# A change to a kernel

A Trainium2 kernel in raw Bass. Each change is traced through the code before it is run; then its result is given, and at the end why.

## The inputs

From the reference program:

~~~python
kernel_name = 'mk_metaformer_d2_conv_nchw2048_r4_c9b098'
~~~

The reference program's inputs, by name, type and shape:

~~~text
x: float32 [16, 512, 16, 12]
L0_conv_A: float32 [512, 512]
L0_conv_W1_t: float32 [8192, 10]
L0_conv_W2_t: float32 [10, 8192]
L0_conv_W1_c: float32 [6144, 10]
L0_conv_W2_c: float32 [10, 6144]
L0_conv_W1_s: float32 [192, 10]
L0_conv_W2_s: float32 [10, 192]
L0_conv_W_gcn: float32 [16, 16]
L0_conv_tcn_w: float32 [16, 16, 1, 3]
L0_conv_tcn_b: float32 [16]
L0_conv_res_w: float32 [16, 16, 1, 1]
L0_conv_res_b: float32 [16]
L0_conv_ln_g: float32 [16]
L0_conv_ln_b: float32 [16]
L0_ffn_Wr: float32 [8, 512]
L0_ffn_Wg: float32 [8, 352, 512]
L0_ffn_Wu: float32 [8, 352, 512]
L0_ffn_Wd: float32 [8, 512, 352]
L1_conv_A: float32 [512, 512]
L1_conv_W1_t: float32 [8192, 10]
L1_conv_W2_t: float32 [10, 8192]
L1_conv_W1_c: float32 [6144, 10]
L1_conv_W2_c: float32 [10, 6144]
L1_conv_W1_s: float32 [192, 10]
L1_conv_W2_s: float32 [10, 192]
L1_conv_W_gcn: float32 [16, 16]
L1_conv_tcn_w: float32 [16, 16, 1, 3]
L1_conv_tcn_b: float32 [16]
L1_conv_res_w: float32 [16, 16, 1, 1]
L1_conv_res_b: float32 [16]
L1_conv_ln_g: float32 [16]
L1_conv_ln_b: float32 [16]
L1_ffn_w_up: float32 [1024, 512]
L1_ffn_w_down: float32 [512, 1024]
~~~

## The kernel

This version passes the check below. Parts that the changes do not touch are left out, as marked.

~~~python
from contextlib import ExitStack
import numpy as np
import concourse.bass as bass
from concourse import mybir
F32 = mybir.dt.float32
F32R = mybir.dt.float32r
BF16 = mybir.dt.bfloat16
I32 = mybir.dt.int32
U32 = mybir.dt.uint32
ALU = mybir.AluOpType
ACT = mybir.ActivationFunctionType
AX = mybir.AxisListType.X
B, N, C, T = 16, 512, 16, 12
CT = C * T
O = 16
RANK = 10
VROW = 32
PROJ = 32
KR = 3 * RANK
NPROJ = VROW + KR
P = 128
NK = N // P
HALF = CT // 2
TH = T // 2
# ... lines 25 to 28 left out
TOKENS = B * CT
CAP = int(1.25 * (TOKENS * 2 / E))
SLOTS = E * CAP
ST = 120
EST = CAP // ST
# ... lines 34 to 51 left out
class Chain:
    def __init__(self, eng, sem):
        self.eng, self.sem, self.base, self.k = eng, sem, 0, 0
    def begin(self, base):
        self.base, self.k = base, 0
    def __call__(self, ins):
        self.k += 1
        ins.then_inc(self.sem, 1)
        self.eng.wait_ge(self.sem, self.base + self.k)
# ... lines 61 to 78 left out
class Constants:
    def __init__(self, nc, s, d, gate_rows):
        self.nc, self.s = nc, s
        (self.ident_in, self.loaded) = s.sems("consts", "ident_in loaded")
        self.pairs = [
            (s.tmask[:, :, :, :], d["k_tmask"]),
# ... lines 85 to 97 left out
    def landed(self, sp):
        sp.wait_ge(self.loaded, 16 * len(self.pairs))
# ... lines 100 to 104 left out
        self.nc.vector.memset(self.s.ones[:, :], 1.0)
def conv_loads(eng, s, d, L, loaded):
    p = lambda n: d[f"L{L}_conv_{n}"]
    wgT, tw, rwT, bias2 = staged(s)
    loads = [
        (wgT, p("W_gcn")), (tw, p("tcn_w")), (rwT, p("res_w")),
# ... lines 111 to 118 stand in the diff
    ]
# ... lines 120 to 172 stand in the diff
def own_time(s, n):
    return s.tmask[:, 0, 1, 0:TH].unsqueeze(2).to_broadcast([HALF, TH, n])
def turns(eng, turn):
    turn(-2, 0, -1, second=False, third=False)
    turn(-1, 1, -1, third=False)
    with eng.Fori(0, B // 2 - 1) as i:
# ... lines 179 to 183 left out
def node_stats(nc, s, step, q, eps):
    even, odd = s.bst[0:HALF, :, 1:3], s.bst[0:HALF, :, 4:6]
    nc.vector.tensor_tensor(s.mv[0:HALF, q, :, :], even, odd, ALU.add)
    step(nc.vector.tensor_tensor(s.dm[0:HALF, :], s.bst[0:HALF, :, 1], s.bst[0:HALF, :, 4], ALU.subtract))
    step(nc.vector.scalar_tensor_tensor(out=s.dm[0:HALF, :], in0=s.dm[0:HALF, :], scalar=0.25,
                                        in1=s.dm[0:HALF, :], op0=ALU.mult, op1=ALU.mult))
    step(nc.vector.scalar_tensor_tensor(out=s.dm[0:HALF, :], in0=s.mv[0:HALF, q, :, 1], scalar=1.0 / N,
                                        in1=s.dm[0:HALF, :], op0=ALU.mult, op1=ALU.add))
    return nc.vector.tensor_scalar(s.vt[0:HALF, q, :], s.dm[0:HALF, :], eps, None, ALU.add)
# ... lines 193 to 196 left out
def since(eng, sem, n):
    if n > 0:
        eng.wait_ge(sem, n)
def stats_of(nc, s, step, rows, q, eps):
    nc.vector.bn_stats(s.bst[0:HALF, 0, :], rows[0])
    step(nc.vector.bn_stats(s.bst[0:HALF, 1, :], rows[1]))
    nc.vector.bn_aggr(s.mv[0:HALF, q, 0, :], s.bst[0:HALF, 0, :])
    step(nc.vector.bn_aggr(s.mv[0:HALF, q, 1, :], s.bst[0:HALF, 1, :]))
    return nc.vector.tensor_scalar(s.vt[0:HALF, q, :], s.mv[0:HALF, q, :, 1], eps, None, ALU.add)
# ... lines 206 to 214 left out
def normalise(nc, s, tag, src, eps, xn_rows, keep=None, prefetch=None, consts=None, tail=None):
    route = keep is not None
    D = 2 if route else 3
    with ExitStack() as ctx:
        (xa_in, sent, kept, slab_turned, stats_done, var_done, rstd_done, shift_done, xn_done, xn_turned,
         nodes_sb, logits_done, raw_done) = s.sems(
            tag,
            "xa_in*4 sent*4 kept*3 slab_turned stats_done var_done rstd_done shift_done xn_done "
            "xn_turned nodes_sb logits_done raw_done")
# ... lines 224 to 227 left out
        psx = [ctx.enter_context(nc.psum_tensor(f"{tag}_psx{q}", [P, 2, 512], F32)) for q in range(D)]
        psa = ctx.enter_context(nc.psum_tensor(f"{tag}_psa", [P, 2, 512], F32))
        psl = ctx.enter_context(nc.psum_tensor(f"{tag}_psl", [P, 512], F32)) if route else None
        with nc.Block() as block:
            @block.sync
            def _(sp):
                def load(b):
                    since(sp, slab_turned, b - 3)
                    sp.dma_start(xa[b % 4][:, :, :], src[b]).then_inc(xa_in[b % 4], 16)
                if consts:
                    consts.first(sp)
                load(0)
                load(1)
                if consts:
# ... lines 242 to 250 stand in the diff
                    if b + 4 < B:
                        load(b + 4)
                for z in range(4):
                    sp.wait_ge(sent[z], B // 4 * 32)
                if consts:
                    consts.landed(sp)
            @block.tensor
            def _(pe):
                if consts:
                    consts.identity(pe)
                def turn_slab(b):
                    pe.wait_ge(xa_in[b % 4], (b // 4 + 1) * 16)
                    since(pe, xn_done, b - D + 1)
                    if route:
                        since(pe, raw_done, b - D + 1)
                    for h in range(2):
                        for k in range(NK):
                            last = nc.tensor.transpose(psx[b % D][0:HALF, h, P * k:P * k + P],
                                                       xa[b % 4][:, k, HALF * h:HALF * h + HALF], s.ident[:, :])
                    last.then_inc(slab_turned, 1)
                def logits(b):
                    pe.wait_ge(nodes_sb, b + 1)
# ... lines 273 to 278 left out
                def turn_back(b):
                    pe.wait_ge(xn_done, b + 1)
                    since(pe, nodes_sb, b)
                    for k in range(NK):
                        for h in range(2):
                            c0 = CT * (k % 2) + HALF * h
                            last = nc.tensor.transpose(psa[:, k // 2, c0:c0 + HALF], xn[b % 4][h][:, P * k:P * k + P],
                                                       s.ident[0:HALF, 0:HALF])
                    last.then_inc(xn_turned, 1)
# ... lines 288 to 295 stand in the diff
                        turn_back(b)
                        since(pe, nodes_sb, b)
                        if b > 0:
                            logits(b - 1)
                    else:
# ... lines 301 to 306 left out
            def _(dve):
                step = Chain(dve, stats_done)
                if consts:
                    consts.fill()
                def copy_nodes(b):
                    dve.wait_ge(xn_turned, b + 1)
                    since(dve, logits_done, b - 1)
                    nc.vector.tensor_copy(na[b % 2][:, :, :].rearrange("p (a k) x -> p a (k x)", a=2),
                                          psa[:, :, 0:2 * CT]).then_inc(nodes_sb, 1)
# ... lines 316 to 318 left out
                def statistics(b):
                    dve.wait_ge(slab_turned, b + 1)
                    stats_of(nc, s, step, [psx[b % D][0:HALF, h, :] for h in range(2)], b % 2,
                             eps).then_inc(var_done, 1)
                for b in range(B + 2):
                    if route and 0 <= b - 2 < B:
                        copy_nodes(b - 2)
                    if 0 <= b - 1 < B:
# ... lines 327 to 336 stand in the diff
            @block.gpsimd
            def _(pool):
                for b in range(B):
                    pool.wait_ge(var_done, b + 1)
                    since(pool, xn_done, b - 1)
                    root(nc, s, b % 2).then_inc(rstd_done, 1)
                if tail:
                    tail.gpsimd()
            @block.scalar
            def _(act):
                def keep_raw(b):
                    act.wait_ge(var_done, b + 1)
                    since(act, kept[b % 3], b // 3 * 32)
                    for h in range(2):
                        last = nc.scalar.activation(raw[b % 3][h], psx[b % D][0:HALF, h, :], ACT.Copy)
                    last.then_inc(raw_done, 1)
                def apply_norm(b):
                    act.wait_ge(shift_done, b + 1)
                    since(act, xn_turned, b - 3)
                    since(act, sent[b % 4], b // 4 * 32)
                    for h in range(2):
                        last = nc.scalar.activation(xn[b % 4][h], psx[b % D][0:HALF, h, :], ACT.Identity,
                                                    bias=s.nm[0:HALF, b % 2, h:h + 1], scale=s.rs[0:HALF, b % 2, h:h + 1])
                    last.then_inc(xn_done, 1)
                def copy_nodes(b):
                    act.wait_ge(xn_turned, b + 1)
                    nc.scalar.activation(
                        s.shared[:, b * (NK * CT):(b + 1) * (NK * CT)].rearrange("p (a x) -> p a x", a=2),
                        psa[:, :, 0:2 * CT], ACT.Copy).then_inc(nodes_sb, 1)
# ... lines 366 to 380 left out
def small_attention(nc, s, tag, chan, clear=False, ternary=None):
    W, X = (C, T) if chan else (T, C)
    n_all, n_half = B * W, HB * W
    w = s.wc if chan else s.wt
    scale = 1.0 / float(np.sqrt(np.float32(N * X)))
    xa = s.shared[:, 0:B * NK * CT].rearrange("p (b k x w) -> p b k x w", b=B, k=NK, w=W)
    mask = s.maskc if chan else s.maskt
    with ExitStack() as ctx:
        (proj_done, proj_sb, chosen, uv_done, score_done, chain_done, expd, probs, turned, turned_sb, folded) = s.sems(
# ... lines 390 to 398 left out
        with nc.Block() as block:
            @block.sync
            def _(sp):
                if ternary:
                    ternary.loads(sp)
                if clear:
                    s.sems.clear_retired(sp)
            @block.tensor
            def _(pe):
                for x in range(X):
                    for k in range(NK):
                        last = nc.tensor.matmul(psp[PROJ * k:PROJ * k + PROJ, 0:n_all], w[:, k, x, :],
# ... lines 411 to 418 left out
                for g in range(2):
                    cols = slice(g * n_half, (g + 1) * n_half)
                    nc.tensor.matmul(pss[g][0:n_half, 0:n_half], s.su[0:RANK, cols], s.sv[0:RANK, cols],
# ... lines 422 to 447 left out
            def _(dve):
                step = Chain(dve, chain_done)
                dve.wait_ge(chosen, 2)
                nc.vector.tensor_copy(s.sv[0:RANK, 0:n_all], psf[1][0:RANK, 0:n_all]).then_inc(uv_done, 1)
                for g in range(2):
                    dve.wait_ge(score_done, g + 1)
                    step(nc.vector.scalar_tensor_tensor(out=s.st[0:n_half, g, 0:n_half], in0=pss[g][0:n_half, 0:n_half],
                                                        scalar=scale, in1=mask[0:n_half, 0:n_half],
                                                        op0=ALU.mult, op1=ALU.add))
# ... lines 457 to 463 left out
                for g in range(2):
# ... lines 465 to 468 left out
                    dve.wait_ge(folded, g + 1)
                    if chan:
                        nc.vector.tensor_copy(s.rc[0:HALF, n_half * g:n_half * g + n_half], psf[g][0:HALF, 0:n_half])
                        nc.vector.tensor_copy(s.rct[0:HALF, n_half * g:n_half * g + n_half],
                                              psf[g][0:HALF, 256:256 + n_half])
# ... lines 474 to 484 stand in the diff
        with nc.Block() as block:
            @block.sync
# ... lines 487 to 496 stand in the diff
                def big_matrix(b):
                    if b >= 2:
                        dve.wait_ge(mixed, ready(b - 2))
                    for h in range(2):
                        last = nc.vector.tensor_tensor(
                            big[b % 2][0:HALF, h, :].rearrange("p (c t) -> p c t", t=T),
                            s.rct[0:HALF, b * C:b * C + C].unsqueeze(2).to_broadcast([HALF, C, T]),
                            s.tmask[:, h, 1, :].unsqueeze(1).to_broadcast([HALF, C, T]), ALU.mult)
                    last.then_inc(big_done, 1)
                if ternary:
                    big_matrix(0)
                    big_matrix(1)
                    ternary.begin(dve)
                    for b in range(2, HB):
                        big_matrix(b)
                        for c in range(3 * b - 6, min(3 * b - 3, 16)):
                            last = ternary.magnitude(c)
                    ternary.step(last)
                    big_matrix(HB)
                    big_matrix(HB + 1)
                    ternary.scales(dve, psq)
                    for b in range(HB + 2, B):
                        big_matrix(b)
                        ternary.round(range(2 * (b - HB - 2), 2 * (b - HB - 2) + 2))
                    for c in range(12, 16, 2):
                        ternary.round(range(c, c + 2))
# ... lines 523 to 526 left out
            def _(pe):
                pe.sem_inc(mixed, LEAD)
                def mix(b, z, i):
                    pe.wait_ge(xn_in[z], dma_ready(i))
                    pe.wait_ge(big_done, ready(b))
                    pe.wait_ge(out_done, free(b, 2))
                    for k in range(NK):
                        for h in range(2):
                            last = nc.tensor.matmul(psm[z % 2][:, k // 2, CT * (k % 2):CT * (k % 2) + CT],
                                                    xnT[z][0:HALF, h, P * k:P * k + P], big[z % 2][0:HALF, h, :],
                                                    start=(h == 0), stop=(h == 1))
                    last.then_inc(mixed, 1)
                with pe.Fori(0, B // 8) as i:
                    for z in range(4):
                        mix(i * 4 + z, z, i)
                if ternary:
                    ternary.across(pe, psq)
                with pe.Fori(B // 8, B // 4) as i:
                    for z in range(4):
                        mix(i * 4 + z, z, i)
            @block.scalar
            def _(act):
                act.sem_inc(out_done, LEAD)
                with act.Fori(0, B // 4) as i:
                    for z in range(4):
                        b = i * 4 + z
                        act.wait_ge(mixed, ready(b))
                        nc.scalar.activation(
                            s.shared[:, bass.ds(b * (NK * CT), NK * CT)].rearrange("p (a x) -> p a x", a=2),
                            psm[z % 2][:, :, 0:2 * CT], ACT.Copy).then_inc(out_done, 1)
CENTRE_STEPS, NORM_STEPS = 3, 6
def graph_conv(nc, s, tag, xn_rows, x_in, x_out, prefetch=None):
    with ExitStack() as ctx:
        (xn_in, xr_in, sent, kron_done, kw_done, kw_sb, uv_done, uv_high, uv_sb, z_done, z_sb,
         score_done, nmax_done, expd, probs, probs_turned, probs_turned_sb, y_done, relu_done, stats_done,
         recip_done, sq_done,
         guess_done, newton_done, rstd_done, scaled, out_done, base_done, gained) = s.sems(
            tag,
            "xn_in*2 xr_in*2 sent*2 kron_done kw_done kw_sb uv_done uv_high uv_sb z_done z_sb "
            "score_done nmax_done expd probs probs_turned probs_turned_sb y_done relu_done stats_done "
            "recip_done sq_done "
            "guess_done newton_done rstd_done scaled out_done base_done gained")
        xnT, xr, kron, kw = [s.xnT0, s.xnT1], [s.xr0, s.xr1], [s.k0, s.k1], [s.kw0, s.kw1]
        u, v, z, y, dv, sq = [s.u0, s.u1], [s.v0, s.v1], [s.z0, s.z1], [s.y0, s.y1], [s.d0, s.d1], s.sqr
# ... lines 571 to 576 left out
        oct_ = lambda t: t[:, :, :].rearrange("p k (t o) -> p (k t) o", o=O)
        flat = lambda t: t[:, :, :].rearrange("p k t -> p (k t)")
        lanes = lambda t: flat(t).unsqueeze(2).to_broadcast([P, NK * T, O])
        gain = lambda t: t[:, :].unsqueeze(1).to_broadcast([P, T, O])
        with nc.Block() as block:
            @block.sync
            def _(sp):
                for q in range(2):
                    sp.sem_inc(xn_in[q], 16)
                    sp.sem_inc(xr_in[q], 16)
                    sp.sem_inc(sent[q], 16)
                def load(b, q):
                    sp.wait_ge(y_done, free(b, 2))
                    sp.dma_start(xnT[q][0:HALF, :, :], xn_rows[b]).then_inc(xn_in[q], 16)
                def load_residual(b, q):
                    sp.wait_ge(out_done, free(b, 2))
                    sp.dma_start(xr[q][:, :, :], x_in[b]).then_inc(xr_in[q], 16)
                def store(b, q):
                    sp.wait_ge(out_done, ready(b))
                    sp.dma_start(x_out[b], y[q][:, :, :]).then_inc(sent[q], 16)
                load(0, 0)
                if prefetch:
                    prefetch(sp)
# ... lines 600 to 603 left out
                with sp.Fori(0, B // 2 - 2) as i:
# ... lines 605 to 615 left out
            def item_turns(eng, turn):
# ... lines 617 to 619 left out
                with eng.Fori(0, B // 2 - 2) as i:
# ... lines 621 to 627 left out
            def _(pe):
                for sem in (kw_done, uv_done, z_done, score_done, probs_turned, y_done):
                    pe.sem_inc(sem, LEAD)
                def kron_weights(b, q):
                    pe.wait_ge(kron_done, ready(b))
                    pe.wait_ge(z_sb, ready(b - 1))
                    for ho in range(2):
                        for h in range(2):
                            last = nc.tensor.matmul(psz[0:HALF, 0, (NPROJ + CT) * ho:(NPROJ + CT) * (ho + 1)],
# ... lines 637 to 639 left out
                def projections(b, q, i):
                    pe.wait_ge(kw_sb, ready(b))
                    pe.wait_ge(xn_in[q], dma_ready(i))
# ... lines 643 to 711 left out
            def _(dve):
                for sem in (kron_done, uv_sb, nmax_done, probs, guess_done, scaled, out_done):
# ... lines 714 to 754 left out
                def variance(b, q):
# ... lines 756 to 763 left out
                    nc.vector.tensor_scalar(s.rstd[:, :, :].bitcast(I32), s.guess[:, :, :], -1.0,
                                            float(0x5F3759DF), ALU.mult, ALU.add).then_inc(guess_done, 1)
# ... lines 766 to 770 left out
                def residual(b, q, i):
# ... lines 772 to 774 left out
                    nc.vector.tensor_tensor(y[q][:, :, :], dv[q][:, :, :], xr[q][:, :, :], ALU.add).then_inc(out_done, 1)
# ... lines 776 to 835 left out
            def _(act):
# ... lines 837 to 844 left out
                def high_uv(b):
# ... lines 846 to 848 left out
                    nc.scalar.activation(s.vh[0:KR, :], psz[VROW:NPROJ, 1, :], ACT.Copy).then_inc(uv_high, 1)
# ... lines 850 to 864 left out
                def relu(b, q, i):
                    act.wait_ge(y_done, ready(b))
                    act.wait_ge(out_done, free(b, 2))
# ... lines 868 to 905 left out
def route(nc, s, d, gate_rows):
    G = TILES * E
    with ExitStack() as ctx:
        (consts_in, chain_done, expd, chosen, counted, gated, gates_out, hots, hots_high, hots_kind, used,
         tabled) = s.sems(
            "rt",
            "consts_in chain_done expd chosen counted gated gates_out hots hots_high hots_kind used tabled")
        def sb(name, shape, dt=F32):
            return ctx.enter_context(nc.sbuf_tensor("r_" + name, shape, dt))
# ... lines 915 to 936 left out
        with nc.Block() as block:
# ... lines 938 to 989 left out
            def _(dve):
# ... lines 991 to 1059 left out
                V.scalar_tensor_tensor(out=s.table[:, 1, :], in0=kind, scalar=float(TOKENS), in1=gate_at[:, :],
                                       op0=ALU.mult, op1=ALU.add).then_inc(tabled, 1)
                step(V.scalar_tensor_tensor(out=spare[:, :], in0=kind, scalar=0.0, in1=spare[:, :],
                                            op0=ALU.is_equal, op1=ALU.mult))
                V.tensor_tensor(s.table[:, 2, :], token[:, :], spare[:, :], ALU.add).then_inc(tabled, 1)
                dve.wait_ge(tabled, 3)
def experts(nc, s, d, tokens, gate_rows, sums):
# ... lines 1067 to 1070 left out
    with ExitStack() as ctx:
        (x_in, sent, gates_in, index_done, places_done, turned, x_high, x_low, gu_high, gu_low, wd_high, wd_low,
         gate_done, up_done, sig_done, half_done, h_done, h_high, h_low, down_done, y_sb) = s.sems(
# ... lines 1074 to 1076 left out
        def sb(name, shape, dt=F32):
            return ctx.enter_context(nc.sbuf_tensor("x_" + name, shape, dt))
        def ps(name):
            return [ctx.enter_context(nc.psum_tensor(f"ex_{name}{q}", [P, 512], F32)) for q in range(2)]
# ... lines 1081 to 1101 left out
        with nc.Block() as block:
            @block.sync
            def _(sp):
# ... lines 1105 to 1108 left out
                s.sems.clear_retired(sp)
            @block.gpsimd
            def _(pool):
# ... lines 1112 to 1125 left out
                def scatter(e, ts):
# ... lines 1127 to 1129 left out
                    for t in ts:
                        pool.wait_ge(y_sb, ready(e * EST + t))
                        nc.gpsimd.indirect_dma_start(sums, row(places[e % 2][:, 1, t:t + 1]), yo[t % 4][:, :], None,
                                                     compute_op=ALU.add).then_inc(sent[t % 4], 16)
                early, late = range(EST // 2), range(EST // 2, EST)
# ... lines 1135 to 1199 left out
            def _(dve):
# ... lines 1201 to 1267 left out
                with dve.Fori(0, E // 2 - 2) as i:
# ... lines 1269 to 1329 left out
def combine(nc, s, tag, raw_rows, eps, xn_rows, x_nodes, prefetch, tail):
    with ExitStack() as ctx:
        (row_in, sent, kept, chain_done, var_done, rstd_done, shift_done, xn_done, raw_turned, back_turned, nodes_sb,
         x_sb) = s.sems(
            tag,
            "row_in*4 sent*3 kept*3 chain_done var_done rstd_done shift_done xn_done raw_turned back_turned nodes_sb "
            "x_sb")
# ... lines 1337 to 1339 left out
        psa = [ctx.enter_context(nc.psum_tensor(f"{tag}_a{q}", [P, 2, 512], F32)) for q in range(2)]
        psx = [ctx.enter_context(nc.psum_tensor(f"{tag}_x{q}", [P, 2, 512], F32)) for q in range(2)]
        with nc.Block() as block:
            @block.sync
            def _(sp):
                def load(b):
                    since(sp, xn_done, b - 3)
                    since(sp, raw_turned, b - 3)
                    for h in range(2):
# ... lines 1349 to 1356 stand in the diff
                    for h in range(2):
                        sp.dma_start(xn_rows[b][:, h, :], xn[b % 3][h]).then_inc(sent[b % 3], 16)
                for z in range(3):
                    sp.wait_ge(sent[z], len(range(z, B, 3)) * 32)
            @block.gpsimd
            def _(pool):
                for b in range(B):
                    pool.wait_ge(var_done, b + 1)
                    since(pool, xn_done, b - 1)
                    root(nc, s, b % 2).then_inc(rstd_done, 1)
                tail.gpsimd()
            @block.vector
            def _(dve):
                step = Chain(dve, chain_done)
                def copy_nodes(b):
                    dve.wait_ge(back_turned, b + 1)
                    nc.vector.tensor_copy(
                        s.shared[:, b * (NK * CT):(b + 1) * (NK * CT)].rearrange("p (a x) -> p a x", a=2),
                        psa[b % 2][:, :, 0:2 * CT]).then_inc(nodes_sb, 1)
# ... lines 1376 to 1380 left out
                    stats_of(nc, s, step, raw[b % 4], b % 2, eps).then_inc(var_done, 1)
                for b in range(B + 2):
                    if 0 <= b - 2 < B:
                        copy_nodes(b - 2)
                    if 0 <= b - 1 < B:
# ... lines 1386 to 1392 stand in the diff
                    for k in range(NK):
                        for h in range(2):
                            c0 = CT * (k % 2) + HALF * h
                            last = nc.tensor.transpose(dst[:, k // 2, c0:c0 + HALF], src[h][:, P * k:P * k + P],
                                                       s.ident[0:HALF, 0:HALF])
                    last.then_inc(sem, 1)
                def turn_raw(b):
                    pe.wait_ge(row_in[b % 4], (b // 4 + 1) * 32)
                    since(pe, x_sb, b - 1)
                    node_major(raw[b % 4], psx[b % 2], raw_turned)
                def turn_back(b):
                    pe.wait_ge(xn_done, b + 1)
                    since(pe, nodes_sb, b - 1)
                    node_major(xn[b % 3], psa[b % 2], back_turned)
# ... lines 1407 to 1417 stand in the diff
                    act.wait_ge(shift_done, b + 1)
                    since(act, back_turned, b - 2)
                    since(act, sent[b % 3], b // 3 * 32)
                    for h in range(2):
                        last = nc.scalar.activation(xn[b % 3][h], raw[b % 4][h], ACT.Identity,
                                                    bias=s.nm[0:HALF, b % 2, h:h + 1], scale=s.rs[0:HALF, b % 2, h:h + 1])
                    last.then_inc(xn_done, 1)
                def copy_x(b):
                    act.wait_ge(raw_turned, b + 1)
                    since(act, kept[b % 3], b // 3 * 16)
                    nc.scalar.activation(x2[b % 3][:, :, :].rearrange("p (a k) x -> p a (k x)", a=2),
                                         psx[b % 2][:, :, 0:2 * CT], ACT.Copy).then_inc(x_sb, 1)
                    act.wait_ge(x_sb, b + 1)
# ... lines 1431 to 1436 left out
class Ternary:
    CHUNK = 512
    CHUNKS = NK * UP // CHUNK
    def __init__(self, nc, s, d, loaded):
        self.nc, self.s, self.d, self.loaded = nc, s, d, loaded
        (self.chain_done, self.summed) = s.sems("qw", "chain_done summed")
        wide = (s.e0, s.e1, s.p0, s.p1, s.pt0, s.pt1)
        slabs = (s.xa0, s.xa1, s.xr0, s.xr1, s.y0, s.y1, s.d0, s.d1, s.sqr, s.na)
        self.raw = [t[:, :] for t in wide] + [t[:, :, :].rearrange("p k x -> p (k x)")[:, 0:self.CHUNK] for t in slabs]
        self.part, self.inv = s.part, s.inv
    def loads(self, eng):
        up, down = self.d["w_up"].rearrange("(k p) i -> k p i", p=P), self.d["w_down"].rearrange("(k p) n -> k p n", p=P)
        for c in range(self.CHUNKS):
            at = self.CHUNK * (c % 2)
            eng.dma_start(self.raw[c], up[c // 2][:, at:at + self.CHUNK]).then_inc(self.loaded, 16)
        for c in range(self.CHUNKS):
            eng.dma_start(self.raw[self.CHUNKS + c], down[c]).then_inc(self.loaded, 16)
    def begin(self, dve):
        self.step = Chain(dve, self.chain_done)
        dve.wait_ge(self.loaded, 32 * self.CHUNKS)
    def magnitude(self, c):
        return self.nc.vector.tensor_reduce(self.part[:, c:c + 1], self.raw[c], AX, ALU.add, apply_absolute_value=True)
    def across(self, pe, ps):
        pe.wait_ge(self.chain_done, 1)
        self.nc.tensor.matmul(ps[:, 0:2 * self.CHUNKS], self.s.ones[:, :], self.part[:, :], start=True,
                              stop=True).then_inc(self.summed, 1)
    def scales(self, dve, ps):
        nc, s, step = self.nc, self.s, self.step
        dve.wait_ge(self.summed, 1)
        step(nc.vector.tensor_reduce(s.wscale[:, :], ps[:, 0:2 * self.CHUNKS].rearrange("p (j c) -> p j c", j=2), AX,
                                     ALU.add))
# ... lines 1468 to 1473 left out
    def round(self, cs):
        nc, s, step = self.nc, self.s, self.step
        for c in cs:
            j = c // self.CHUNKS
            last = nc.vector.tensor_scalar(self.raw[c], self.raw[c], self.inv[:, j:j + 1], MAGIC, ALU.mult, ALU.add)
# ... lines 1479 to 1485 left out
def feed_forward(nc, s, x_in, x_out):
    SQ_STEPS = 3
    with ExitStack() as ctx:
        (slab_in, xr_in, sent, raw_turned, stats_done, quant_done, square_steps, var_done,
         rstd_done, shift_done,
         tn_done, q1f_done, q1_done, q1_turned, q1_sb, dq_done, up_done, relu_done, squared, sq_scaled, scale2_done,
         q2_done, q2_turned, q2_sb, factors, down_done, scaled, back_turned, out_done) = s.sems(
# ... lines 1493 to 1496 left out
            "q2_done*2 q2_turned q2_sb factors down_done scaled back_turned out_done")
        def sb(name, shape, dt=F32):
            return ctx.enter_context(nc.sbuf_tensor(f"ff_{name}", shape, dt))
# ... lines 1500 to 1514 left out
        psx = ctx.enter_context(nc.psum_tensor("ff_x", [P, 2, 512], F32))
# ... lines 1516 to 1522 left out
        def slab_turns(eng, turn):
# ... lines 1524 to 1527 left out
            with eng.Fori(1, B // 2 - 1) as i:
# ... lines 1529 to 1533 left out
        with nc.Block() as block:
            @block.sync
            def _(sp):
# ... lines 1537 to 1543 left out
                def load_residual(b, q):
                    sp.wait_ge(out_done, free(b * 2 + 1, 4))
                    sp.dma_start(xr[q][:, :, :], x_in[b]).then_inc(xr_in[q], 16)
                def store(b, q):
                    sp.wait_ge(out_done, ready(b * 2 + 1))
# ... lines 1549 to 1551 left out
                with sp.Fori(0, B // 2 - 2) as i:
# ... lines 1553 to 1564 left out
            def _(pe):
# ... lines 1566 to 1608 left out
                def turn_out(b, h):
                    n = b * 2 + h
                    pe.wait_ge(scaled, ready(n))
                    pe.wait_ge(out_done, free(n, 1))
# ... lines 1613 to 1637 left out
            def _(dve):
# ... lines 1639 to 1689 left out
                def residual(b, q, h, i):
# ... lines 1691 to 1695 left out
                    V.tensor_tensor(yo[q][:, :, :].rearrange("p k (c t) -> p k t c", t=T)[:, :, TH * h:TH * h + TH, :],
                                    in_time(psf[:, 0:NK * HALF].rearrange("p (k x) -> p k x", k=NK)),
                                    in_time(xr[q][:, :, HALF * h:HALF * h + HALF]), ALU.add).then_inc(out_done, 1)
# ... lines 1699 to 1804 left out
def conv_buffers(nc, s, ctx, L):
    def sb(name, shape, dt=F32):
        return ctx.enter_context(nc.sbuf_tensor(f"L{L}_{name}", shape, dt))
    s.adj = sb("adj", [P, NK, N])
    s.wc = sb("wc", [P, NK, T, PROJ])
    s.wt = sb("wt", [P, NK, C, PROJ])
    s.wm = sb("wm", [HALF, 2, NPROJ + CT])
    s.res = sb("res", [P, 2, HALF])
# ... lines 1813 to 1819 left out
    s.y1 = sb("y1", [P, NK, CT])
# ... lines 1821 to 1830 left out
    s.kw0 = sb("kw0", [P, 2, NPROJ + CT])
    s.kw1 = sb("kw1", [P, 2, NPROJ + CT])
# ... lines 1833 to 1847 left out
    s.sp = sb("sp", [P, 2, P])
# ... lines 1849 to 1870 left out
    s.lng = sb("lng", [P, O])
    s.lnb = sb("lnb", [P, O])
    s.shared = sb("shared", [P, B * NK * CT])
def shape_constants():
# ... lines 1875 to 1877 left out
    row = np.arange(P) % PROJ
# ... lines 1879 to 1899 left out
def build(nc, d, out):
    node_major = lambda a: a.rearrange("b (k p) x -> b p k x", p=P)
    by_partition = lambda a: a.rearrange("b p (k x) -> b p k x", k=NK)
    rows = lambda a: a.rearrange("(b h p) n -> b p h n", b=B, h=2)
    dram = lambda n, shape, dt=F32: nc.dram_tensor(n, shape, dt, kind="Internal").ap()
    xn_rows, sums = dram("xn_rows", [TOKENS, N]), dram("sums", [TOKENS + EST * ST, N])
# ... lines 1906 to 1909 left out
    s.sems = Semaphores(nc)
    def sb(ctx, name, shape, dt=F32):
        return ctx.enter_context(nc.sbuf_tensor("s_" + name, shape, dt))
    with ExitStack() as top:
        s.ident = sb(top, "ident", [P, P])
        s.tmask = sb(top, "tmask", [HALF, 2, 3, T])
# ... lines 1916 to 1930 left out
        with ExitStack() as ctx:
            conv_buffers(nc, s, ctx, 0)
            (loaded,) = s.sems("loads0", "loaded")
            weights = ConvWeights(nc, s, 0, loaded)
            normalise(nc, s, "n0", by_partition(d["x"]), 1e-6, rows(xn_rows),
# ... lines 1936 to 1942 stand in the diff
        with ExitStack() as ctx:
            s.sems.retire()
            s.gu, s.wd = sb(ctx, "gu", [P, NK, 2 * INNER]), sb(ctx, "wd", [P, len(IK), N])
            (s.gu_in, s.wd_in) = s.sems("weights", "gu_in wd_in")
            route(nc, s, d, gate_rows)
            experts(nc, s, d, xn_rows, gate_rows, sums)
            s.sems.reuse()
        with ExitStack() as ctx:
# ... lines 1951 to 1954 left out
            with ExitStack() as conv:
                conv_buffers(nc, s, conv, 1)
                (loaded,) = s.sems("loads1", "loaded")
                weights = ConvWeights(nc, s, 1, loaded)
                combine(nc, s, "join", rows(raw_rows), 1e-6, rows(xn_rows), by_partition(x2),
                        prefetch=lambda eng: conv_loads(eng, s, d, 1, loaded), tail=weights)
                s.sems.retire()
                (quantised,) = s.sems("loads2", "ternary")
# ... lines 1963 to 1969 stand in the diff
        s.sems.ctx.close()
def lay_out(inputs):
    a = {n: np.asarray(v) for n, v in inputs.items()}
    d = dict(shape_constants())
    slabs = a["x"].transpose(0, 1, 3, 2).reshape(B, NK, P, CT)
    d["x"] = slabs.transpose(0, 2, 1, 3).reshape(B, P, NK * CT)
    for L in range(2):
        g = lambda n: a[f"L{L}_conv_{n}"]
        def put(n, v):
            d[f"L{L}_conv_{n}"] = v
        put("A", g("A"))
# ... lines 1981 to 1985 left out
        pair_t = padded(g("W1_t").reshape(C, N, RANK), g("W2_t").T.reshape(C, N, RANK), PROJ, RANK)
        put("wt", pair_t.transpose(1, 0, 2).reshape(N, C * PROJ))
        put("wc", padded(g("W1_c").reshape(N, T, RANK), g("W2_c").T.reshape(N, T, RANK), PROJ, RANK).reshape(N, T * PROJ))
        by_time = lambda w: w.reshape(C, T, RANK).transpose(1, 0, 2).reshape(CT, RANK)
        put("ws", padded(np.tile(by_time(g("W1_s")), 3), np.tile(by_time(g("W2_s").T), 3), NPROJ, VROW))
        put("W_gcn", g("W_gcn").T)
        put("tcn_w", g("tcn_w")[:, :, 0, :].transpose(1, 2, 0).reshape(O, 3 * O))
        put("res_w", g("res_w")[:, :, 0, 0].T)
        for n in ("tcn_b", "res_b", "ln_g", "ln_b"):
            put(n, g(n).reshape(1, O))
# ... lines 1996 to 2014 left out
~~~

## The check

Each version is built for the chip and then run in the instruction-level simulator with its race detector on. The run must end, and the outputs must be finite and agree with the reference within bounds. A version can fail by a data race, a semaphore race, a deadlock, NaN or inf, wrong values, a read of memory that it has not written, or a refusal by the build. The simulator fills memory that was never written with NaN and refuses most reads of bytes that still belong to an earlier tile.

## Change 1, to the kernel above

~~~diff
--- before.py
+++ after.py
@@ -111,8 +111,6 @@
         (bias2[:, 0:O], p("tcn_b")), (bias2[:, O:2 * O], p("res_b")),
         (s.wm[:, :, 0:NPROJ], p("ws").rearrange("(h p) r -> p h r", p=HALF)),
         (s.wc[:, :, :, :], p("wc").rearrange("(k p) (x r) -> p k x r", p=P, r=PROJ)),
-        (s.wt[:, :, :, :], p("wt").rearrange("(k p) (x r) -> p k x r", p=P, r=PROJ)),
-        (s.adj[:, :, :], p("A").rearrange("(k p) m -> p k m", p=P)),
         (s.lng[:, :], p("ln_g").to_broadcast([P, O])),
         (s.lnb[:, :], p("ln_b").to_broadcast([P, O])),
         (s.xnT0[HALF:HALF + 1, :, :], d["k_ones"]), (s.xnT1[HALF:HALF + 1, :, :], d["k_ones"]),
@@ -120,53 +118,70 @@
     assert len(loads) == CONV_LOADS
     for dst, src in loads:
         eng.dma_start(dst, src).then_inc(loaded, 16)
-CONV_LOADS = 13
+CONV_LOADS = 11
+def late_loads(eng, s, d, L, late):
+    p = lambda n: d[f"L{L}_conv_{n}"]
+    eng.dma_start(s.wt[:, :, :, :], p("wt").rearrange("(k p) (x r) -> p k x r", p=P, r=PROJ)).then_inc(late, 16)
+    eng.dma_start(s.adj[:, :, :], p("A").rearrange("(k p) m -> p k m", p=P)).then_inc(late, 16)
 def staged(s):
     small = s.y0[:, :, :].rearrange("p k x -> p (k x)")
     return small[0:C, 0:16], small[0:O, 16:64], small[0:C, 64:80], small[HALF:HALF + 1, 700:732]
 class ConvWeights:
+    AT = 2 * CT
+    BATCH = 9
     def __init__(self, nc, s, L, loaded):
         self.nc, self.s, self.loaded = nc, s, loaded
-        (self.prep_done, self.replicas_done, self.mix_done) = s.sems(f"w{L}", "prep_done replicas_done mix_done")
+        (self.prep_done, self.replicas_done, self.mix_done, self.mix_taken) = s.sems(
+            f"w{L}", "prep_done replicas_done mix_done mix_taken")
         self.small = s.y0[:, :, :].rearrange("p k x -> p (k x)")
         self.lhs_g, self.lhs_i = self.small[0:C, 96:96 + CT], self.small[0:C, 288:288 + CT]
-    def vector(self, dve, ps):
+        self.mixed = s.y1[0:HALF, 0:2, 0:4 * O]
+    def prepare(self, dve):
         nc, s = self.nc, self.s
         wgT, tw, rwT, bias2 = staged(s)
-        tmp = self.small[0:HALF, 480:480 + CT]
-        step = Chain(dve, self.prep_done)
+        self.step = Chain(dve, self.prep_done)
         dve.wait_ge(self.loaded, 16 * CONV_LOADS)
         nc.vector.tensor_scalar(s.wm[:, :, 0:KR], s.wm[:, :, 0:KR], 1.0 / float(np.sqrt(np.float32(CT))), None, ALU.mult)
         nc.vector.tensor_copy(self.lhs_g.rearrange("p (t c) -> p t c", t=T),
                               wgT.unsqueeze(1).to_broadcast([C, T, C])).then_inc(self.replicas_done, 1)
         nc.vector.tensor_copy(self.lhs_i.rearrange("p (t c) -> p t c", t=T),
                               s.ident[0:C, 0:C].unsqueeze(1).to_broadcast([C, T, C])).then_inc(self.replicas_done, 1)
-        step(nc.vector.tensor_tensor(bias2[:, 0:O], bias2[:, 0:O], bias2[:, O:2 * O], ALU.add))
-        step(nc.vector.tensor_copy(
+        self.step(nc.vector.tensor_tensor(bias2[:, 0:O], bias2[:, 0:O], bias2[:, O:2 * O], ALU.add))
+        nc.vector.tensor_copy(
             s.res[HALF:HALF + 1, :, :].rearrange("p h (t o) -> p (h t) o", o=O),
-            bias2[:, 0:O].unsqueeze(1).to_broadcast([1, T, O])))
-        dve.wait_ge(self.mix_done, 1)
-        for h in range(2):
-            rows = lambda x, n: x.unsqueeze(1).to_broadcast([HALF, n, O])
-            mask = lambda dt: s.tmask[:, h, dt, :].unsqueeze(2).to_broadcast([HALF, T, O])
-            mix = s.wm[:, h, NPROJ:NPROJ + CT].rearrange("p (t o) -> p t o", t=T)
-            tm = tmp.rearrange("p (t o) -> p t o", t=T)
-            step(nc.vector.tensor_tensor(mix, rows(ps[0:HALF, h, 0:O], T), mask(0), ALU.mult))
-            for dt in (1, 2):
-                step(nc.vector.tensor_tensor(tm, rows(ps[0:HALF, h, O * dt:O * dt + O], T), mask(dt), ALU.mult))
-                step(nc.vector.tensor_tensor(mix, mix, tm, ALU.add))
-            step(nc.vector.tensor_tensor(
-                s.res[0:HALF, h, :].rearrange("p (t o) -> p t o", o=O),
-                rows(ps[0:HALF, h, 64:64 + O], TH), own_time(s, O), ALU.mult))
+            bias2[:, 0:O].unsqueeze(1).to_broadcast([1, T, O]))
     def tensor(self, pe, ps):
         nc = self.nc
         _, tw, rwT, _ = staged(self.s)
         pe.wait_ge(self.replicas_done, 2)
         for h in range(2):
             cols = slice(HALF * h, HALF * h + HALF)
-            nc.tensor.matmul(ps[0:HALF, h, 0:3 * O], self.lhs_g[:, cols], tw, start=True, stop=True)
-            last = nc.tensor.matmul(ps[0:HALF, h, 64:64 + O], self.lhs_i[:, cols], rwT, start=True, stop=True)
+            nc.tensor.matmul(ps[0:HALF, h, self.AT:self.AT + 3 * O], self.lhs_g[:, cols], tw, start=True, stop=True)
+            last = nc.tensor.matmul(ps[0:HALF, h, self.AT + 3 * O:self.AT + 4 * O], self.lhs_i[:, cols], rwT,
+                                    start=True, stop=True)
         last.then_inc(self.mix_done, 1)
+    def take(self, dve, ps):
+        dve.wait_ge(self.mix_done, 1)
+        self.nc.vector.tensor_copy(self.mixed, ps[0:HALF, 0:2, self.AT:self.AT + 4 * O]).then_inc(self.mix_taken, 1)
+        dve.wait_ge(self.mix_taken, 1)
+    def taken(self, pe):
+        pe.wait_ge(self.mix_taken, 1)
+    def mix(self, h, dt):
+        nc, s, step = self.nc, self.s, self.step
+        rows = lambda x, n: x.unsqueeze(1).to_broadcast([HALF, n, O])
+        mask = s.tmask[:, h, dt, :].unsqueeze(2).to_broadcast([HALF, T, O])
+        tap = rows(self.mixed[:, h, O * dt:O * dt + O], T)
+        mix = s.wm[:, h, NPROJ:NPROJ + CT].rearrange("p (t o) -> p t o", t=T)
+        tm = self.small[0:HALF, 480:480 + CT].rearrange("p (t o) -> p t o", t=T)
+        if dt == 0:
+            step(nc.vector.tensor_tensor(mix, tap, mask, ALU.mult))
+        else:
+            step(nc.vector.tensor_tensor(tm, tap, mask, ALU.mult))
+            step(nc.vector.tensor_tensor(mix, mix, tm, ALU.add))
+        if dt == 2:
+            step(nc.vector.tensor_tensor(
+                s.res[0:HALF, h, :].rearrange("p (t o) -> p t o", o=O),
+                rows(self.mixed[:, h, 3 * O:4 * O], TH), own_time(s, O), ALU.mult))
     def gpsimd(self):
         for padded in (self.s.u0, self.s.u1, self.s.v0, self.s.v1):
             self.nc.gpsimd.memset(padded[:, :].bitcast(F32), 0.0)
@@ -242,9 +257,9 @@
                     consts.rest(sp)
                 load(2)
                 load(3)
-                if prefetch:
-                    prefetch(sp)
                 for b in range(B):
+                    if prefetch and b == 4:
+                        prefetch(sp)
                     sp.wait_ge(xn_done, b + 1)
                     for h in range(2):
                         sp.dma_start(xn_rows[b][:, h, :], xn[b % 4][h]).then_inc(sent[b % 4], 16)
@@ -288,8 +303,10 @@
                 for b in range(D):
                     turn_slab(b)
                 for b in range(B):
-                    if tail and b == B - 1:
-                        tail.tensor(pe, psx[1])
+                    if tail and b == tail.BATCH:
+                        since(pe, nodes_sb, b)
+                        tail.tensor(pe, psa)
+                        tail.taken(pe)
                     if route:
                         if b + D < B:
                             turn_slab(b + D)
@@ -327,10 +344,13 @@
                         take_shift(b - 1)
                     if b < B:
                         statistics(b)
-                if consts:
-                    consts.landed(dve)
-                if tail:
-                    tail.vector(dve, psx[1])
+                    if tail and b == tail.BATCH:
+                        consts.landed(dve)
+                        tail.prepare(dve)
+                    if tail and b == tail.BATCH + 2:
+                        tail.take(dve, psa)
+                    if tail and b > tail.BATCH + 2:
+                        tail.mix(*divmod(b - tail.BATCH - 3, 3))
                 if route:
                     dve.wait_ge(logits_done, B)
                     nc.vector.tensor_copy(s.logits[:, :], psl[0:HALF, 0:TILES * E])
@@ -474,11 +494,11 @@
                     else:
                         nc.vector.tensor_copy(s.rt[0:HALF, :, n_half * g:n_half * g + n_half],
                                               psf[g][0:HALF, 0:2 * n_half].rearrange("p (h x) -> p h x", h=2))
-def mix_channels(nc, s, tag, xn_rows, ternary=None):
+def mix_channels(nc, s, tag, xn_rows, d, L, ternary=None):
     with ExitStack() as ctx:
-        (xn_in, big_done, mixed, out_done) = s.sems(
+        (xn_in, big_done, mixed, out_done, late) = s.sems(
             tag,
-            "xn_in*4 big_done mixed out_done")
+            "xn_in*4 big_done mixed out_done late")
         xnT, big = [s.xnT0, s.xnT1, s.raw0, s.raw1], [s.k0, s.k1]
         psm = [ctx.enter_context(nc.psum_tensor(f"{tag}_ps{q}", [P, 2, 512], F32)) for q in range(2)]
         psq = ctx.enter_context(nc.psum_tensor(f"{tag}_psq", [P, 512], F32)) if ternary else None
@@ -487,10 +507,14 @@
             def _(sp):
                 for z in range(4):
                     sp.sem_inc(xn_in[z], 16)
-                with sp.Fori(0, B // 4) as i:
+                for z in range(4):
+                    sp.dma_start(xnT[z][0:HALF, :, :], xn_rows[z]).then_inc(xn_in[z], 16)
+                late_loads(sp, s, d, L, late)
+                with sp.Fori(1, B // 4) as i:
                     for z in range(4):
                         sp.wait_ge(mixed, free(i * 4 + z, 4))
                         sp.dma_start(xnT[z][0:HALF, :, :], xn_rows[i * 4 + z]).then_inc(xn_in[z], 16)
+                sp.wait_ge(late, 32)
             @block.vector
             def _(dve):
                 dve.sem_inc(big_done, LEAD)
@@ -1349,8 +1373,9 @@
                         sp.dma_start(raw[b % 4][h], raw_rows[b][:, h, :]).then_inc(row_in[b % 4], 16)
                 for b in range(4):
                     load(b)
-                prefetch(sp)
                 for b in range(B):
+                    if b == 3:
+                        prefetch(sp)
                     if b + 4 < B:
                         load(b + 4)
                     sp.wait_ge(xn_done, b + 1)
@@ -1386,7 +1411,12 @@
                         take_shift(b - 1)
                     if b < B:
                         statistics(b)
-                tail.vector(dve, psx[0])
+                    if b == tail.BATCH - 1:
+                        tail.prepare(dve)
+                    if b == tail.BATCH + 1:
+                        tail.take(dve, psa[tail.BATCH % 2])
+                    if b > tail.BATCH + 2:
+                        tail.mix(*divmod(b - tail.BATCH - 3, 3))
             @block.tensor
             def _(pe):
                 def node_major(src, dst, sem):
@@ -1407,11 +1437,13 @@
                 turn_raw(0)
                 turn_raw(1)
                 for b in range(B):
+                    if b == tail.BATCH:
+                        since(pe, nodes_sb, b - 1)
+                        tail.tensor(pe, psa[b % 2])
+                        tail.taken(pe)
                     turn_back(b)
                     if b + 2 < B:
                         turn_raw(b + 2)
-                pe.wait_ge(x_sb, B - 1)
-                tail.tensor(pe, psx[0])
             @block.scalar
             def _(act):
                 def apply_norm(b):
@@ -1936,7 +1968,7 @@
                       prefetch=lambda eng: conv_loads(eng, s, d, 0, loaded),
                       consts=Constants(nc, s, d, gate_rows), tail=weights)
             small_attention(nc, s, "c0", True)
-            mix_channels(nc, s, "m0", rows(xn_rows))
+            mix_channels(nc, s, "m0", rows(xn_rows), d, 0)
             small_attention(nc, s, "t0", False)
             graph_conv(nc, s, "g0", rows(xn_rows), by_partition(d["x"]), by_partition(x1))
             normalise(nc, s, "n1", by_partition(x1), 1e-5, rows(xn_rows), keep=rows(raw_rows))
@@ -1963,7 +1995,7 @@
                 ternary = Ternary(nc, s, d, quantised)
                 small_attention(nc, s, "c1", True, clear=True, ternary=ternary)
                 s.sems.reuse()
-                mix_channels(nc, s, "m1", rows(xn_rows), ternary)
+                mix_channels(nc, s, "m1", rows(xn_rows), d, 1, ternary)
                 small_attention(nc, s, "t1", False)
                 graph_conv(nc, s, "g1", rows(xn_rows), by_partition(x2), by_partition(x3))
             feed_forward(nc, s, by_partition(x3), node_major(out))
~~~

### Trace

1. Hunks, in order.
   - `conv_loads` drops `wt` and `adj`; `CONV_LOADS` goes from 13 to 11.
   - `late_loads` is new, on semaphore `late`.
   - `ConvWeights.vector` splits into `prepare`, `take` and `mix`. New: semaphore `mix_taken`, scratch `mixed` in `s.y1`, PSUM columns from `AT`=384.
   - `normalise`: prefetch moves to b==4, the PE tail to b==9 in `psa`, and the DVE tail to trips 9, 11 and 12-17.
   - `mix_channels`: first four loads peeled, `late_loads`, a final wait.
   - `combine`: prefetch at b==3, PE tail at b==9 in `psa[1]`, DVE tail at 8, 10 and 12-17.
   - `build`: passes `d` and the layer.

2. Load count. The list is wgT, tw, rwT (3), two bias2, wm, wc, lng, lnb and two `k_ones` rows: 11 entries. `prepare` waits for 16*11 = 176, the full total, so partial DMA increments cannot satisfy it early. The old list was 13. The assert holds.

3. Do `wt` and `adj` land before their readers? `small_attention` takes `w = s.wc if chan else s.wt`, so c0/c1 read `wc` and only t0/t1 read `wt`. `adj` is the graph matrix; its reader is not printed, but `graph_conv` follows t0/t1. `late_loads` runs in m0/m1, and `sp.wait_ge(late, 32)` stands at the end of the sync stream. Two DMAs add 16 each, so 32 means both are complete, which is the sharing the Trainium skill's DMA page permits; a partial value would prove nothing. Closed by that wait ahead of the next block.

4. Peeled loads. `xn_in[z]` starts at 16 by `sem_inc`, the first DMA takes it to 32, and `Fori(1, 4)` continues with i=1..3. The removed wait `mixed >= free(z, 4)` for batches 0..3 guarded tiles that no mix of this block had yet used. Batch 4 still waits for `free(4, 4)`, i.e. for mix 0, which itself waited for DMA 0, so two DMAs on one `xn_in[z]` are not in flight together. The total is still four loads per slot.

5. PSUM placement. A `psa` bank has 512 fp32 columns; node copies read `0:2 * CT` = 0:384. The tail uses 384:432 and 432:448, within the bank. Output is 96 partitions in each of two banks. Both matmuls have start=True, and the second clears the bits of the first's columns but not its data; neither accumulates afterwards. Later transposes overwrite.

6. Bank conflict in n0? At PE b=9, `since(pe, nodes_sb, 9)` means ACT copies 0..8 are finished, so no reader is on `psa`. `mix_done` rides on the last matmul; matmuls complete in order, so it covers all four. DVE `take` waits for it, copies, and PE stands at `taken` until `mix_taken`. ACT copy 9 needs `xn_turned` 10, which follows `turn_back(9)`, after `taken`. Only one engine is on the bank at a time.

7. Does that PE stall close a cycle in n0? DVE must reach `take` at trip 11, passing `take_shift(9)`, `statistics(10)`, `take_shift(10)` and `statistics(11)`. `statistics(11)` needs `slab_turned` 12. PE turned 0,1,2 first; the branch with one `turn_slab(b + D)` per trip is left out for the non-route case, but n0 has D=3 and the slot reuse wait `xn_done, b - D + 1` fits it: trips 0..8 turn 3..11, giving 12 before the tail. `turn_slab(11)` needs `xn_done` 9, i.e. `apply_norm(8)`, whose shift is issued in DVE trip 9. Its trip has `take_shift(8)` ahead of `prepare`.

8. Other waits in n0. PE needs `replicas_done` 2, issued by `prepare` at DVE trip 9. That waits for `loaded` 176, issued by SP at b=4 before its wait for `xn_done` 5, which is far behind. PE also needs `nodes_sb` 9: copy 8 needs `xn_turned` 9, given by `turn_back(8)` on trip 8. If ACT runs `apply_norm(9)` or even `apply_norm(10)` ahead of copy 8, those need shifts from DVE trips 10 and 11, both before `take`, and `xn_turned` 6 or 7. Pool's `root(10)` needs `xn_done` 9. The ACT loop is not printed, but neither ordering forms a cycle.

9. `combine`. `psa[9 % 2]` is `psa[1]`, last used by batch 7. `since(pe, nodes_sb, 8)` covers copies 0..7; copy 8 may run on `psa[0]`, other banks. `take` names `psa[BATCH % 2]`, the same buffer. DVE trip 10 runs `copy_nodes(8)` (needs `back_turned` 9, PE trip 8), `take_shift(9)` and `statistics(10)` before `take`. Row 10 is loaded by SP at b=6, needing `xn_done` 7 and `raw_turned` 7. `prepare` at trip 8 needs loads issued by SP at b=3, after `xn_done` 3. No cycle. `turn_back(9)` then reuses `psa[1]` only after `taken`.

10. The removed `pe.wait_ge(x_sb, B - 1)` protected `psx[0]` for the old tail; the tail no longer writes there.

11. Trip counts for `mix`. `range(B + 2)` ends at 17; b=12..17 gives 0..5, and `divmod(.., 3)` gives h 0,1 with dt 0,1,2. All six run. In the passing text each h did mask 0, then 1 and 2 with adds, then `res`; the same products arise. The `res` tap is `3 * O:4 * O`, matching the matmul at `AT + 3 * O`. The gap column 64 of the old layout became 48 on both writer and reader.

12. DVE ordering. `self.step` is a `Chain` on `prep_done` with base 0, and each call waits for its own count; interleaving with the `stats_done` chain shares no semaphore. `mixed` is written by `take`, followed by `dve.wait_ge(self.mix_taken, 1)` before any `mix` read. That matters because the Trainium skill's VectorE page says program order alone leaves a dependent read stale. `tm` is read behind a step and rewritten behind another. The `s.res[HALF:...]` copy lost its step; nothing in this block reads it, and the other `res` writes are on partitions 0:96. The bias sum it reads is still stepped.

13. Constants. `mix` reads `tmask`, and `prepare` reads `ident`; in n0 `consts.landed(dve)` precedes `prepare`, and `ident` had to land before PE's transposes whose results DVE already waited for. In layer 1 they persist.

14. Is `s.y1` free in n0 and join? `mixed` occupies partitions 0:96, slices 0:2, columns 0:64. The buffer lists of both functions are left out, so an alias of `y1` with `xa`, `xn` or `x2` cannot be excluded. Printed uses are `graph_conv` and `Ternary`, the latter in later blocks. `y0` was already shared this way.

15. Semaphores: `mix_taken` and `late` add two per layer; retired ones are recycled, but the allocator is not printed and no total can be formed. Every increment on the new ones is waited for inside its block, so `clear_retired` meets none in flight.

16. Weighing: no certain fault follows from the printed lines. The riskiest new access is the tail's write into live `psa`, closed by `since(pe, nodes_sb, b)` before and `tail.taken(pe)` after. The residual risks are an unseen `y1` alias and the semaphore total. The forecast is a pass.

Verdict before the run: it passes the check (chance of passing: 80 in 100).

### Result

The version passed the check. It also gave the right result on a Trainium2 chip.

## Why change 1 passed

A near version read memory that it had not written, or went out of bounds:

~~~text
RuntimeError: Attempt to read data for psum tensor n0_psa (id: 4) accessed memory that's partially uninitialized
~~~

From that version to this one:

~~~diff
--- before.py
+++ after.py
@@ -136,5 +136,5 @@
         self.small = s.y0[:, :, :].rearrange("p k x -> p (k x)")
         self.lhs_g, self.lhs_i = self.small[0:C, 96:96 + CT], self.small[0:C, 288:288 + CT]
-        self.mixed = s.y1[0:HALF, 0:2, 0:80]
+        self.mixed = s.y1[0:HALF, 0:2, 0:4 * O]
     def prepare(self, dve):
         nc, s = self.nc, self.s
@@ -158,10 +158,10 @@
             cols = slice(HALF * h, HALF * h + HALF)
             nc.tensor.matmul(ps[0:HALF, h, self.AT:self.AT + 3 * O], self.lhs_g[:, cols], tw, start=True, stop=True)
-            last = nc.tensor.matmul(ps[0:HALF, h, self.AT + 64:self.AT + 64 + O], self.lhs_i[:, cols], rwT,
+            last = nc.tensor.matmul(ps[0:HALF, h, self.AT + 3 * O:self.AT + 4 * O], self.lhs_i[:, cols], rwT,
                                     start=True, stop=True)
         last.then_inc(self.mix_done, 1)
     def take(self, dve, ps):
         dve.wait_ge(self.mix_done, 1)
-        self.nc.vector.tensor_copy(self.mixed, ps[0:HALF, 0:2, self.AT:self.AT + 80]).then_inc(self.mix_taken, 1)
+        self.nc.vector.tensor_copy(self.mixed, ps[0:HALF, 0:2, self.AT:self.AT + 4 * O]).then_inc(self.mix_taken, 1)
         dve.wait_ge(self.mix_taken, 1)
     def taken(self, pe):
@@ -182,5 +182,5 @@
             step(nc.vector.tensor_tensor(
                 s.res[0:HALF, h, :].rearrange("p (t o) -> p t o", o=O),
-                rows(self.mixed[:, h, 64:64 + O], TH), own_time(s, O), ALU.mult))
+                rows(self.mixed[:, h, 3 * O:4 * O], TH), own_time(s, O), ALU.mult))
     def gpsimd(self):
         for padded in (self.s.u0, self.s.u1, self.s.v0, self.s.v1):
~~~

The easiest place to break was the single copy in `take`: it reads `self.AT:self.AT + 4 * O`, columns 384:448, on 96 partitions of both banks. Every one of those columns must have a matmul write first, because the transposes and node copies cover only 0:384.

The writes are `self.AT:self.AT + 3 * O` (384:432) and `self.AT + 3 * O:self.AT + 4 * O` (432:448), for both h. They meet with no gap, and `dve.wait_ge(self.mix_done, 1)` follows the last of them.

The near version put the second matmul at `self.AT + 64`, columns 448:464, and copied 384:464. Columns 432:448 had no writer, so the copy was refused. The message names n0_psa and "partially uninitialized"; the reading instruction and the columns are not named, but these are the only lines that differ. The deciding rule, that a PSUM read must cover only written bytes, comes from the message and the check.

The second risk is the tail writing into live `psa`. `since(pe, nodes_sb, b)` before it (`b - 1` in `combine`, which has two `psa` buffers) and `tail.taken(pe)` after it keep PE apart from the node copies and from `take`.

The trace in hindsight. The forecast was right. Steps 5 and 6 decided it, with step 11: they give the written columns as 384:432 and 432:448 and note the gap at 64 became 48. They never state that the copy reads exactly 384:448, the point on which the near version failed.

Step 14 (`y1` aliases), step 15 (semaphore total), step 3 (reader of `adj`) and the non-route PE order in step 7 rested on left-out lines; the pass settles that none fails this check.

To carry over. When one copy replaces several separate PSUM reads, check that the matmul outputs cover every column of its span, since a gap between two outputs is read although no later instruction uses it.
